# A change to a kernel

A Trainium2 kernel in raw Bass. Each change is traced through the code before it is run; then its result is given, and at the end why.

## The inputs

From the reference program:

~~~python
kernel_name = 'mk_adj_ffn_d2_adj_r2_6a599c'
~~~

The reference program's inputs, by name, type and shape:

~~~text
x: float32 [128, 128, 128]
adj: int32 [128, 128, 128]
L0_gnn_W: float32 [128, 128]
L0_gnn_a_1: float32 [128, 1]
L0_gnn_a_2: float32 [128, 1]
L0_gnn_a_12: float32 [128, 128]
L0_gnn_W_1: float32 [128, 128]
L0_gnn_W_2: float32 [128, 128]
L0_ffn_gate_w: float32 [128, 8]
L0_ffn_gate_b: float32 [8]
L0_ffn_w1: float32 [8, 128, 512]
L0_ffn_b1: float32 [8, 512]
L0_ffn_w2: float32 [8, 512, 128]
L0_ffn_b2: float32 [8, 128]
L1_gnn_W: float32 [128, 128]
L1_gnn_a: float32 [2, 128]
L1_gnn_bias: float32 [128]
L1_ffn_W_gat: float32 [128, 16]
L1_ffn_att_src: float32 [4, 4]
L1_ffn_att_dst: float32 [4, 4]
L1_ffn_b_gat: float32 [16]
L1_ffn_ln_gamma: float32 [16]
L1_ffn_ln_beta: float32 [16]
L1_ffn_W1: float32 [4, 128, 256]
L1_ffn_b1: float32 [4, 256]
L1_ffn_W2: float32 [4, 256, 128]
L1_ffn_b2: float32 [4, 128]
L1_ffn_edge_index: int32 [2, 524288]
~~~

## The kernel

This version passes the check below. Parts that the changes do not touch are left out, as marked.

~~~python
import math
from contextlib import ExitStack
import concourse.bass as bass
from concourse import mybir
ALU = mybir.AluOpType
ACT = mybir.ActivationFunctionType
F32 = mybir.dt.float32
BF16 = mybir.dt.bfloat16
I32 = mybir.dt.int32
U32 = mybir.dt.uint32
AX_X = mybir.AxisListType.X
P = 128
GRAPHS = NODES = FEAT = 128
PER = 4
GROUPS = GRAPHS // PER
WIDE = PER * FEAT
EPS = 1e-5
SLOPE = 0.2
# ... lines 19 to 45 left out
UNIT = 4
# ... lines 47 to 60 left out
def ge(engine, semaphore, value):
    if isinstance(value, int) and value <= 0:
        return
    engine.wait_ge(semaphore, value)
def across(ap, n):
    return bass.AP(ap.tensor, 0, [[0, P], [1, n]])
def live(n, total=GROUPS):
    return not isinstance(n, int) or 0 <= n < total
# ... lines 69 to 80 left out
    def __init__(self, sem, tag, stats, scratch, rstd, shift, before=None):
# ... lines 82 to 102 left out
        act.activation(self.scratch[:, 1, :], self.scratch[:, 2, :], ACT.Sqrt).then_inc(self.rooted, 1)
    def dve_behind_root(self, dve):
        s, t = self.scratch, self.stats
        dve.wait_ge(self.rooted, self.turn + 1)
        dve.reciprocal(self.rstd[:, :], s[:, 1, :]).then_inc(self.made, 1)
        dve.tensor_tensor(s[:, 0, :], t[:, :, 1], t[:, :, 4], ALU.add).then_inc(self.made, 1)
        dve.wait_ge(self.made, self.steps + 7)
        dve.scalar_tensor_tensor(self.shift[:, :], s[:, 0, :], -0.5, self.rstd[:, :], ALU.mult, ALU.mult).then_inc(self.done, 1)
class SumNorm:
    def __init__(self, sem, stats, mean, scratch, rstd, shift, squares, before=None):
        if before is None:
            self.made, self.rooted, self.done = (sem(f"norm_{n}_x0") for n in ("step", "root", "done"))
        else:
            self.made, self.rooted, self.done = before.made, before.rooted, before.done
        self.turn = 0 if before is None else before.turn + 1
        self.steps = 6 * self.turn
        self.stats, self.mean, self.scratch, self.rstd, self.shift, self.squares = stats, mean, scratch, rstd, shift, squares
    def dve_before_root(self, dve):
        s, t = self.scratch, self.stats
        last = t[:, -PER:, :]
        spread, sq = s[:, 0, 0:PER], s[:, 0, PER:2 * PER]
        dve.tensor_tensor(spread, last[:, :, 1], last[:, :, 4], ALU.subtract).then_inc(self.made, 1)
        dve.wait_ge(self.made, self.steps + 1)
        dve.scalar_tensor_tensor(sq, spread, 0.25 * FEAT, spread, ALU.mult, ALU.mult).then_inc(self.made, 1)
        dve.wait_ge(self.made, self.steps + 2)
        dve.tensor_tensor(sq, sq, last[:, :, 2], ALU.add).then_inc(self.made, 1)
        dve.wait_ge(self.made, self.steps + 3)
        dve.tensor_tensor(last[:, :, 0], sq, last[:, :, 5], ALU.add).then_inc(self.made, 1)
        dve.wait_ge(self.made, self.steps + 4)
        dve.wait_ge(self.squares, (self.turn + 1) * (t.shape[1] // PER - 1))
        dve.tensor_scalar(s[:, 2, :], t[:, :, 0], 1.0 / FEAT, EPS, ALU.mult, ALU.add).then_inc(self.made, 1)
    def act_root(self, act):
        act.wait_ge(self.made, self.steps + 5)
        act.activation(self.scratch[:, 1, :], self.scratch[:, 2, :], ACT.Sqrt).then_inc(self.rooted, 1)
    def dve_behind_root(self, dve):
        dve.wait_ge(self.rooted, self.turn + 1)
        dve.reciprocal(self.rstd[:, :], self.scratch[:, 1, :]).then_inc(self.made, 1)
        dve.wait_ge(self.made, self.steps + 6)
        dve.tensor_tensor(self.shift[:, :], self.mean, self.rstd[:, :], ALU.mult).then_inc(self.done, 1)
class Attention:
    def __init__(self, sem, layer, x, masked, stats, rstd, shift, ident, w, view, small, banks, masked_s, key_made):
        def s(name):
            return sem(f"g{layer}_{name}")
        self.first = layer == 0
        self.x, self.masked, self.stats, self.rstd, self.shift, self.ident, self.w = x, masked, stats, rstd, shift, ident, w
        self.sides = 2 if self.first else 1
        self.feat, self.featT = view(0, 2, PER, FEAT), view(1024, 2, PER, NODES)
        self.deep = 3 if self.first else 4
        self.columns = self.sides * FEAT + 1
        self.right = view(2048, self.deep, PER, self.columns)
        self.near = slice((self.sides - 1) * FEAT, self.columns)
        self.queries = view(5136, 2, PER, NODES)
        self.low, self.score = view(6160, PER, NODES), view(6672, 2, PER, NODES)
# ... lines 156 to 161 stand in the diff
        self.b_right = banks[:, 2:2 + self.sides, :].rearrange("p b i -> p (b i)").rearrange("p (v s i) -> p v s i", v=PER, s=self.sides)
        self.normed, self.turned, self.featT_s, self.asked, self.queries_s, self.righted, self.right_s = map(
            s, ("normed", "turned", "featT", "asked", "queries", "righted", "right"))
        self.scored, self.low_s, self.score_s, self.below_s, self.exped, self.probs_turned, self.probsT_s, self.out_s = map(
            s, ("scored", "low", "score", "below", "exped", "probs_turned", "probsT", "out"))
        self.shared, self.held, self.under_s, self.grown_s, self.elu, self.updated, self.stats_s = map(
            s, ("shared", "held", "under", "grown", "elu", "updated", "stats"))
        self.masked_s = masked_s
    def act_step(self, act, n, u):
            b, a, f = n + 2, n + 3, n + 4
            if live(n):
                act.wait_ge(self.probs_turned, n + 1)
                ge(act, self.out_s, n)
                act.activation(self.probsT[:, :, :], self.b_probsT[:, :, :], ACT.Copy).then_inc(self.probsT_s, 1)
            if live(b):
                act.wait_ge(self.scored, b + 1)
                ge(act, self.score_s, b)
                act.activation(self.low[:, :, :], self.b_score[:, :, :], ACT.Copy, scale=SLOPE).then_inc(self.low_s, 1)
            if live(a):
                act.wait_ge(self.turned, a + 1)
                ge(act, self.scored, a - 1)
                act.activation(self.featT[:, (u + 3) % 2, :, :], self.b_featT[:, :, :], ACT.Copy).then_inc(self.featT_s, 1)
            if live(f):
# ... lines 185 to 191 stand in the diff
                                          bias=self.below[:, (u + 2) % 2, v:v + 1])
                last.then_inc(self.exped, 1)
    def pe_step(self, pe, n, u):
            w = self.w
            b, a = n + 2, n + 3
            if live(n):
                pe.wait_ge(self.exped, n + 1)
                ge(pe, self.probsT_s, n)
                for v in range(PER):
                    last = pe.transpose(self.b_probsT[:, v, :], self.probs[:, u % 2, v, :], self.ident)
                last.then_inc(self.probs_turned, 1)
            if live(b):
                f = self.featT[:, (u + 2) % 2, :, :]
                ge(pe, self.score_s, b)
                pe.matmul(self.b_score[:, :, :], w["fill"], self.masked[:, bass.ds(b * PER, PER), :], start=True, stop=False)
                pe.wait_ge(self.featT_s, b + 1)
                pe.matmul(self.b_score[:, :, :], w["key_side"], f, start=False, stop=False)
                for v in range(PER):
                    last = pe.matmul(self.b_score[:, v, :], f[:, v, :], w["query_side"], start=False, stop=(v == PER - 1))
                last.then_inc(self.scored, 1)
            if live(a):
                pe.wait_ge(self.normed, a + 1)
                ge(pe, self.featT_s, a)
                for v in range(PER):
                    last = pe.transpose(self.b_featT[:, v, :], self.feat[:, (u + 3) % 2, v, :], self.ident)
                last.then_inc(self.turned, 1)
            if live(n):
                pe.wait_ge(self.probsT_s, n + 1)
                pe.wait_ge(self.right_s, n + 1)
                ge(pe, self.updated, n)
                for v in range(PER):
                    last = pe.matmul(self.b_near[:, v, 0:FEAT + 1], self.probsT[:, v, :], self.right[:, n % self.deep, v, self.near], start=True, stop=True)
                last.then_inc(self.out_s, 1)
            if live(a):
                f = self.featT[:, (u + 3) % 2, :, :]
                pe.wait_ge(self.featT_s, a + 1)
                ge(pe, self.right_s, a)
                for v in range(PER):
                    last = pe.matmul(self.b_right[:, v, :, :], f[:, v, :], w["other"], start=True, stop=True)
                last.then_inc(self.righted, 1)
    def act_step_first(self, act, n, u):
            m, b, a, f = n - 1, n + 2, n + 3, n + 4
            if live(b):
                act.wait_ge(self.scored, b + 1)
                ge(act, self.score_s, b)
                act.activation(self.low[:, :, :], self.b_score[:, :, :], ACT.Copy, scale=SLOPE).then_inc(self.low_s, 1)
            if live(a):
                act.wait_ge(self.turned, a + 1)
                ge(act, self.scored, a - 1)
                act.activation(self.featT[:, (u + 3) % 2, :, :], self.b_featT[:, :, :], ACT.Copy).then_inc(self.featT_s, 1)
            if live(n):
                act.wait_ge(self.probs_turned, n + 1)
                ge(act, self.out_s, n)
                act.activation(self.probsT[:, :, :], self.b_probsT[:, :, :], ACT.Copy).then_inc(self.probsT_s, 1)
            if live(m):
                act.wait_ge(self.held, m + 1)
                act.activation(self.under[:, :, :], self.out[:, :, :], ACT.Relu, scale=-1.0).then_inc(self.under_s, 1)
            if live(b):
                act.wait_ge(self.righted, b + 1)
                ge(act, self.held, b - 2)
                act.activation(self.right[:, b % self.deep, :, 0:2 * FEAT], self.b_right.rearrange("p v s i -> p v (s i)"), ACT.Copy).then_inc(self.right_s, 1)
            if live(m):
                act.wait_ge(self.under_s, m + 1)
                ge(act, self.updated, m)
                act.activation(self.grown[:, :, :], self.under[:, :, :], ACT.Exp, scale=-1.0).then_inc(self.grown_s, 1)
            if live(a):
                act.wait_ge(self.asked, a + 1)
                ge(act, self.scored, a - 1)
                act.activation(self.queries[:, (u + 3) % 2, :, :], self.b_queries[:, :, :], ACT.Identity, bias=self.w["key_side"]).then_inc(self.queries_s, 1)
            if live(f):
# ... lines 262 to 268 stand in the diff
                                          bias=self.below[:, (u + 2) % 2, v:v + 1])
                last.then_inc(self.exped, 1)
    def pe_step_first(self, pe, n, u, first, middle):
            w = self.w
            b, a = n + 2, n + 3
            if live(b):
                f = self.featT[:, (u + 2) % 2, :, :]
                ge(pe, self.score_s, b)
                pe.wait_ge(self.masked_s, b + 1)
                pe.matmul(self.b_score[:, :, :], w["fill"], self.masked[:, bass.ds(b * PER, PER), :], start=True, stop=False)
                pe.wait_ge(self.queries_s, b + 1)
                for v in range(PER):
                    pe.matmul(self.b_score[:, v, :], self.queries[:, (u + 2) % 2, v, :], f[:, v, :], start=False, stop=False)
                    last = pe.matmul(self.b_score[:, v, :], f[:, v, :], w["query_side"], start=False, stop=(v == PER - 1))
                last.then_inc(self.scored, 1)
            if live(a):
                pe.wait_ge(self.normed, a + 1)
                ge(pe, self.featT_s, a)
                ge(pe, self.queries_s, a)
                for v in range(PER):
                    last = pe.transpose(self.b_featT[:, v, :], self.feat[:, (u + 3) % 2, v, :], self.ident)
                last.then_inc(self.turned, 1)
            if live(n):
                first()
                pe.wait_ge(self.exped, n + 1)
                ge(pe, self.probsT_s, n)
                for v in range(PER):
                    last = pe.transpose(self.b_probsT[:, v, :], self.probs[:, u % 2, v, :], self.ident)
                last.then_inc(self.probs_turned, 1)
            if live(a):
                f = self.featT[:, (u + 3) % 2, :, :]
                pe.wait_ge(self.featT_s, a + 1)
                ge(pe, self.queries_s, a)
                pe.matmul(self.b_queries[:, :, :], w["bilinear"], f, start=True, stop=True).then_inc(self.asked, 1)
                ge(pe, self.right_s, a)
                for v in range(PER):
                    last = pe.matmul(self.b_right[:, v, :, :], f[:, v, :], w["other"], start=True, stop=True)
                last.then_inc(self.righted, 1)
            if live(n):
                pe.wait_ge(self.probsT_s, n + 1)
                pe.wait_ge(self.right_s, n + 1)
                ge(pe, self.held, n)
                for v in range(PER):
                    last = pe.matmul(self.b_near[:, v, 0:FEAT + 1], self.probsT[:, v, :], self.right[:, n % self.deep, v, self.near], start=True, stop=True)
                last.then_inc(self.out_s, 1)
            middle()
    def dve_held(self, dve, m):
        if not live(m):
            return
        dve.wait_ge(self.out_s, m + 1)
        dve.reciprocal(self.share[:, :].unsqueeze(2), self.b_near[:, :, FEAT:FEAT + 1]).then_inc(self.shared, 1)
        dve.wait_ge(self.shared, m + 1)
        for v in range(PER):
            if self.first:
                last = dve.scalar_tensor_tensor(self.out[:, v, :], self.b_near[:, v, 0:FEAT], self.share[:, v:v + 1], self.right[:, m % self.deep, v, 0:FEAT],
                                                ALU.mult, ALU.add)
            else:
                q = self.x[:, m * PER + v, :]
                last = dve.scalar_tensor_tensor(q, self.b_near[:, v, 0:FEAT], self.share[:, v:v + 1], q, ALU.mult, ALU.add)
        last.then_inc(self.held if self.first else self.updated, 1)
# ... lines 329 to 339 stand in the diff
        dve.wait_ge(self.righted, a + 1)
        ge(dve, self.out_s, a - 3)
        dve.tensor_tensor(self.right[:, a % 4, :, 0:FEAT], self.b_right[:, :, 0, :],
                          self.w["bias"].unsqueeze(1).to_broadcast([P, PER, FEAT]), ALU.add).then_inc(self.right_s, 1)
    def dve_updated(self, dve, m):
        if not live(m):
            return
        mine = self.x[:, m * PER:(m + 1) * PER, :]
        if self.first:
            dve.wait_ge(self.grown_s, m + 1)
            dve.scalar_tensor_tensor(self.out[:, :, :], self.grown[:, :, :], -1.0, self.out[:, :, :], ALU.add, ALU.max).then_inc(self.elu, 1)
            dve.wait_ge(self.elu, m + 1)
            dve.tensor_tensor(mine, mine, self.out[:, :, :], ALU.add).then_inc(self.updated, 1)
        if self.first and m % 8 != 7:
            return
        dve.wait_ge(self.updated, m + 1)
        bn(dve, self.stats, self.x, m).then_inc(self.stats_s, 1)
class Gate:
    def __init__(self, sem, x, updated, chunk, ident, weight, featT, b_featT, b_out, into, stats, squared):
        self.stats, self.squared, self.squares = stats, squared, sem("gate_squares")
        self.turned, self.featT_s, self.projected, self.kept = (sem(f"gate_{n}") for n in ("turned", "featT", "projected", "kept"))
        self.x, self.updated, self.chunk, self.ident, self.weight, self.into = x, updated, chunk, ident, weight, into
        self.featT, self.b_featT, self.b_out = featT, b_featT, b_out
    def pe_turn(self, pe, g):
        pe.wait_ge(self.updated, g + 1)
        ge(pe, self.featT_s, g)
        for v in range(PER):
            last = pe.transpose(self.b_featT[:, v, :], self.x[:, g * PER + v, :], self.ident)
        last.then_inc(self.turned, 1)
    def act_copy(self, act, g):
        act.wait_ge(self.turned, g + 1)
        ge(act, self.projected, g)
        act.activation(self.featT[:, :, :], self.b_featT[:, :, :], ACT.Copy).then_inc(self.featT_s, 1)
    def pe_project(self, pe, g):
        pe.wait_ge(self.featT_s, g + 1)
        ge(pe, self.kept, g)
        for v in range(PER):
            last = pe.matmul(self.b_out[:, v, :], self.featT[:, v, :], self.weight, start=True, stop=True)
        last.then_inc(self.projected, 1)
    def dve_keep(self, dve, g):
        dve.wait_ge(self.projected, g + 1)
        at = g % self.chunk * PER
        dve.tensor_scalar(self.into[:, at:at + PER, :], self.b_out[:, :, :], 1.0, None, ALU.mult).then_inc(self.kept, 1)
    def act_square(self, act, g):
        act.wait_ge(self.kept, g + 1)
        ge(act, self.squares, g - g // self.chunk)
        for v in range(PER):
            q = g * PER + v
            last = act.activation(self.squared[:, v, :], self.x[:, q, :], ACT.Square, bias=self.into[:, g % self.chunk * PER + v, EXPERTS:EXPERTS + 1],
                                  accum_out=self.stats[:, q, 0:1])
        last.then_inc(self.squares, 1)
class Projection:
    def __init__(self, sem, tag, x, rstd, shift, ident, weight, cols, into, view, banks, lo=0, turned_in=(0, 1), put_in=(2, 3)):
# ... lines 393 to 398 left out
    def act_step(self, act, n, u):
            a, f = n + 1, n + 2
            if live(a):
# ... lines 402 to 404 left out
            if live(f):
                ge(act, self.turned, f - 1)
                normalise(act, self.feat[:, u % 2, :, :], self.x, self.rstd, self.shift, f).then_inc(self.normed, 1)
    def pe_step(self, pe, n, u):
            a = n + 1
            if live(a):
# ... lines 411 to 415 left out
            if live(n):
# ... lines 417 to 424 left out
def front(nc, sem, a, x, x_in, stats, scratch, rstd, shift, masked, tab, W, fills, ident, ones, upto, row_id, wanted, counted, found,
          keys_dram, slots_dram, rows_dram, edges_dram, ids_dram, table_dram, block, ping, ids, ids_in, known, free_semaphores):
    with ExitStack() as ctx:
# ... lines 428 to 442 left out
        banks = ctx.enter_context(nc.psum_tensor("banks", [P, 8, 512], F32))
# ... lines 444 to 455 left out
        att0 = Attention(sem, 0, x, masked, stats, rstd, shift, ident,
# ... lines 457 to 482 left out
        gate = Gate(sem, x, att0.updated, GATED, ident, gate_w[:, :], of(spare, 1024, PER, NODES),
# ... lines 484 to 486 left out
        for c in range(CHUNKS):
            cols = slice(c * ROWS, (c + 1) * ROWS)
            x0_norms.append(SumNorm(sem, stats[:, cols, :], logits[:, :, EXPERTS], scratch[:, :, cols], rstd[:, cols], shift[:, cols], gate.squares,
                                    x0_norms[-1] if c else None))
        route, less, exped, chosen_s, ranked, placed, ordered, routed = (sem(f"route_{n}") for n in (
            "step", "less", "exp", "chosen", "ranked", "placed", "order", "done"))
        LAG, CHUNK = 12, GROUPS // 4
        gat = Projection(sem, "gat", x, rstd, shift, ident, gat_w[:, :], TAB, tab, view, banks, 4112, (1, 1), (3, 3))
        gat_norms = []
        for c in range(GROUPS // CHUNK):
            cols = slice(c * CHUNK * PER, (c + 1) * CHUNK * PER)
            gat_norms.append(Norm(sem, "gat", stats[:, cols, :], scratch[:, :, cols], rstd[:, cols], shift[:, cols], gat_norms[-1] if c else None))
        gnn1_norms = []
        for c in range(GROUPS // CHUNK):
            cols = slice(c * CHUNK * PER, (c + 1) * CHUNK * PER)
            gnn1_norms.append(Norm(sem, "gnn1", stats[:, cols, :], scratch[:, :, cols], rstd[:, cols], shift[:, cols], gnn1_norms[-1] if c else None))
        ROOTED_AT, BEHIND_AT = {1: 1, 9: 2, 17: 3}, {1: 1, 9: 2, 17: 3}
        tabled = sem("tabled")
        sent_normed, sent = sem("sent_normed"), (sem("sent_even"), sem("sent_odd"))
        STEPS = EXPERTS * SLOT_GROUPS
        w1, w2 = view(0, 2, HIDDEN), view(1024, 2, HC, FEAT)
        RING = 5
        rows = [view(7168 + k * PER * SLOT, PER, SLOT) for k in range(RING)]
        rowsT, hid, res = view(9768, 2, WIDE), view(2048, 2, HC, WIDE), view(6144, 2, PER, FEAT)
        b_rowsT = banks[:, 0, :].rearrange("p (r i) -> p r i", r=PER)
        b_hid, b_res = banks[:, 1:4, :], banks[:, 4:6, :].rearrange("p u (r i) -> p u r i", r=PER)
        w_in, res_out = ((sem(f"x0_{n}_even"), sem(f"x0_{n}_odd")) for n in ("w", "out"))
        rows_in = [sem(f"x0_rows{k}") for k in range(RING)]
        rows_turned, rowsT_s, hid_mm, hid_s, res_mm, res_s = (sem(f"x0_{n}") for n in ("turned", "rowsT", "hid_mm", "hid", "res_mm", "res"))
        slots_v = slots_dram.rearrange("(k p r) d -> k p r d", p=P, r=PER)
        tokens_v = rows_dram.rearrange("(b i) d -> i b d", i=NODES)
        token_s, marked, unwritten = sem("x0_token"), sem("marked"), sem("unwritten")
        got = view(9232, 2, PER, FEAT)
        came, added, got_stats = (sem("got_even"), sem("got_odd")), sem("got_added"), sem("got_stats")
        BATCH, SEARCH, FETCHED = 8, 8, 7
        def rank_views():
            free = from_to["sorted"][1]
            def part_of(lo, *shape):
                names = "abcd"[:len(shape)]
                return free[:, lo:lo + math.prod(shape)].rearrange(f"p ({' '.join(names)}) -> p {' '.join(names)}", **dict(zip(names, shape)))
            hot_node = free[:, 0:BATCH * P].bitcast(BF16).rearrange("p (u c j) -> p u c j", u=2, c=BATCH)
            hot_graph = free[:, BATCH * P:3 * BATCH * P].bitcast(BF16).rearrange("p (u c j) -> p u c j", u=2, c=BATCH)
            lo = 3 * BATCH * P
            return (hot_node, hot_graph, part_of(lo, 3 * P), part_of(lo + 3 * P, 3 * P).bitcast(I32), part_of(lo + 6 * P, 2, FAN),
                    part_of(lo + 7 * P, 2, FAN).bitcast(I32))
        held, whole, below = (adjacent[:, c, 0:2 * P].bitcast(F32) for c in range(3))
        held_v = held.rearrange("p (q m) -> p q m", m=MATES)
        b_held, b_upto, b_whole = banks[:, 0, 0:2 * P], banks[:, 1, 0:P], banks[:, 2, 0:P]
        span_s, rank, hot, counted_s, summed, ranked_s = (sem(f"rank_{n}") for n in ("span", "step", "hot", "counted", "summed", "done"))
        flat_adj = adjacent[:, :, :].rearrange("p c f -> p (c f)").bitcast(F32)
        in_arena = view(10256, 4, SEARCH, FAN)
        in_masks = flat_adj[:, SEARCH * FAN:4 * SEARCH * FAN].rearrange("p (u c f) -> p u c f", u=3, c=SEARCH)
        fetched = [in_arena[:, u, :, :] for u in range(4)] + [in_masks[:, u, :, :] for u in range(3)]
        before = flat_adj[:, 0:SEARCH * FAN].rearrange("p (c f) -> p c f", c=SEARCH)
        fetched_s, compared, looked = [sem(f"fetched{u}") for u in range(FETCHED)], sem("compared"), sem("looked")
        early = [att0.normed, att0.turned, att0.featT_s, att0.asked, att0.queries_s, att0.righted, att0.right_s, att0.scored, att0.low_s, att0.score_s,
                 att0.below_s, att0.exped, att0.probs_turned, att0.probsT_s, att0.out_s, att0.shared, att0.held, att0.under_s, att0.grown_s, att0.elu,
                 att0.updated, att0.stats_s, gate.turned, gate.featT_s, gate.projected, gate.kept, gate.squares, route, less, exped, chosen_s, ranked, placed, ordered, routed,
                 half_ready, turned, copied, rows_turned, rowsT_s, hid_mm, hid_s, res_mm, *rows_in, *w_in, sent_normed, *sent]
        HALF, BLOCKS = COLS // 2, COLS // P
        HALVED = 4
        TURNS_AFTER = {0: (0, 1, 2, 3), 9: (4,), 10: (5, 6, 7), 19: (8,), 20: (9, 10, 11), 29: (12,), 30: (13,), 31: (14,), 32: (15,), 41: (16,),
                       42: (17,), 43: (18,), 44: (19,), 53: (20,), 54: (21,), 56: (22,), 57: (23,), 66: (24,), 67: (25,), 69: (26,), 71: (27,)}
        from_to = {}
        REPEAT = 16
        key, spread_a, spread_b = (view(k * COLS, COLS).bitcast(I32) for k in range(3))
        KEY_PARTS = ((spread_a, 2 * MATES * NODES * (UNITS - 1) << LOG_NODES), (spread_b, 2 * NODES << 6),
                     (spread_a, NODE_BIT << 16), (spread_b, 3 * NODE_BIT << LOG_NODES))
        def clears(table):
            return -(-(math.prod(table.shape) // P) // (CLEAR * REPEAT))
        def clear(sp, table, done):
            flat = table.rearrange("(p r) d -> p (r d)", p=P)
            width = math.gcd(flat.shape[1], CLEAR)
            for c in range(clears(table)):
                part = flat[:, c * CLEAR * REPEAT:min((c + 1) * CLEAR * REPEAT, flat.shape[1])].rearrange("p (r w) -> p r w", w=width)
                sp.dma_start(part, zeros[:, 0:width].unsqueeze(1).to_broadcast(list(part.shape))).then_inc(done, 16)
        @block.vector
        def _(dve):
            steps = [0]
            def step(ins):
                ins.then_inc(made, 1)
                steps[0] += 1
            def join():
                dve.wait_ge(made, steps[0])
            def link(ins):
                step(ins)
                join()
            def mirrored(a, b, c):
                va = a[:, :].rearrange("p (m t c) -> p m t c", t=2, c=c)
                vb = b[:, :].rearrange("p (m t c) -> p m t c", t=2, c=c)
                for t, op in ((0, ALU.min), (1, ALU.max)):
                    step(dve.tensor_tensor(vb[:, :, t, :], va[:, :, 0, :], va[:, :, 1, ::-1], op))
                join()
            def upwards(a, b, c):
                va = a.rearrange("p (m t c) -> p m t c", t=2, c=c)
                vb = b.rearrange("p (m t c) -> p m t c", t=2, c=c)
                for t, op in ((0, ALU.min), (1, ALU.max)):
                    step(dve.tensor_tensor(vb[:, :, t, :], va[:, :, 0, :], va[:, :, 1, :], op))
                join()
            def across_halves(a, b, q):
                cols = slice(q * HALF // 2, (q + 1) * HALF // 2)
                va, vb = a[:, :].rearrange("p (t c) -> p t c", t=2), b[:, :].rearrange("p (t c) -> p t c", t=2)
                for t, op in ((0, ALU.min), (1, ALU.max)):
                    step(dve.tensor_tensor(vb[:, t, cols], va[:, 0, cols], va[:, 1, cols], op))
            def sort():
                a, b = ping, pong
                link(dve.tensor_scalar(b[:, :], a[:, :], sense[:, 0:1], None, ALU.mult))
                a, b = b, a
                for k in range(1, LOG_COLS):
                    mirrored(a, b, 1 << (k - 1))
                    a, b = b, a
                    yield "row"
                    for j in range(k - 2, -1, -1):
# ... lines 600 to 670 left out
            link(dve.memset(att0.right[:, :, :, 2 * FEAT:2 * FEAT + 1], 1.0))
# ... lines 672 to 674 left out
            dve.tensor_reduce(gat_w[:, GAT:TAB], att_part[:, :, :].rearrange("p a (h e) -> p (a h) e", h=HEADS), AX_X, ALU.add).then_inc(gat_made, 1)
            advance(4)
            asked = [0]
            def link2(ins):
                ins.then_inc(route, 1)
                asked[0] += 1
                dve.wait_ge(route, asked[0])
            def wide(ap):
                return ap.unsqueeze(2).to_broadcast([P, ROWS, EXPERTS])
            def choose(c):
                L = logits[:, :, 0:EXPERTS]
                dve.wait_ge(x0_norms[c].done, c + 1)
                link2(dve.tensor_tensor(L, L, wide(x0_norms[c].rstd), ALU.mult))
                link2(dve.tensor_tensor(L, L, gate_b[:, :].unsqueeze(1).to_broadcast([P, ROWS, EXPERTS]), ALU.add))
                link2(dve.tensor_reduce(best[:, :], L, AX_X, ALU.max))
                dve.tensor_tensor(work[:, :, :], L, wide(best[:, :]), ALU.subtract).then_inc(less, 1)
                dve.wait_ge(less, c + 1)
                link2(dve.scalar_tensor_tensor(L, work[:, :, :], 0.0, order[:, :].unsqueeze(1).to_broadcast([P, ROWS, EXPERTS]), ALU.is_equal, ALU.mult))
                link2(dve.tensor_reduce(first_of[:, :], L, AX_X, ALU.max))
                if c:
                    link2(dve.tensor_copy(taken[:, :, 0:1], ahead[:, :, ROWS:ROWS + 1]))
                link2(dve.tensor_tensor(taken[:, :, 1:ROWS + 1].rearrange("p e n -> p n e"), L, wide(first_of[:, :]), ALU.is_equal))
                flat = "p e n -> p (e n)"
                dve.tensor_tensor_scan(ahead[:, :, :].rearrange(flat), resets[:, :, :].rearrange(flat), taken[:, :, :].rearrange(flat), 0.0,
                                       ALU.mult, ALU.add).then_inc(chosen_s, 1)
            def place(c):
                cols = slice(c * ROWS, (c + 1) * ROWS)
                dve.wait_ge(exped, c + 1)
                link2(dve.tensor_reduce(prob[:, :], grown[:, :, :], AX_X, ALU.add))
                link2(dve.reciprocal(prob[:, :], prob[:, :]))
                dve.wait_ge(ranked, c + 1)
                dve.tensor_tensor(work[:, :, :], b_place[:, :, :].rearrange("p e n -> p n e"), taken[:, :, 1:ROWS + 1].rearrange("p e n -> p n e"),
                                  ALU.mult).then_inc(placed, 1)
                dve.wait_ge(placed, c + 1)
                link2(dve.tensor_reduce(best[:, :], work[:, :, :], AX_X, ALU.add))
                link2(dve.tensor_scalar(base[:, :], first_of[:, :], -float(CAPACITY), float(EXPERTS * CAPACITY - 1), ALU.mult, ALU.add))
                link2(dve.tensor_scalar(kept[:, :], best[:, :], float(CAPACITY), None, ALU.is_le))
                link2(dve.scalar_tensor_tensor(base[:, :], best[:, :], float(CAPACITY), base[:, :], ALU.min, ALU.add))
                link2(dve.tensor_tensor(mark[:, cols, 1], prob[:, :], kept[:, :], ALU.mult))
                link2(dve.tensor_scalar(kept[:, :], kept[:, :], -float(1 << 20), float(1 << 20), ALU.mult, ALU.add))
                link2(dve.tensor_tensor(base[:, :], base[:, :], kept[:, :], ALU.add))
                link2(dve.tensor_copy(send[:, cols], base[:, :]))
                dve.sem_inc(routed, 1)
            dve.wait_ge(gate_in, 32)
            dve.wait_ge(gate_summed, 1)
            dve.scalar_tensor_tensor(gate_w[:, 0:EXPERTS], b_centre_gate, -1.0 / FEAT, gate_w[:, 0:EXPERTS], ALU.mult, ALU.add).then_inc(gate_centred, 1)
            dve.memset(gate_w[:, EXPERTS:EXPERTS + 1], -1.0 / FEAT).then_inc(gate_centred, 1)
            for n in range(-2, LAST_OF[-1] + 3):
                if n - 1 in PROJECTED:
                    g = PROJECTED[n - 1]
                    if g == 0:
                        dve.wait_ge(ordered, 6)
                        link2(dve.tensor_copy(order[:, :], order_i[:, :]))
                        dve.tensor_copy(mark[:, :, 0], mark_i[:, :]).then_inc(marked, 1)
                    gate.dve_keep(dve, g)
                    dve.wait_ge(gate.kept, g + 1)
                att0.dve_held(dve, n - 1)
                att0.dve_scores(dve, n + 2)
                if n - 1 in LAST_OF:
                    x0_norms[LAST_OF.index(n - 1)].dve_behind_root(dve)
                    choose(LAST_OF.index(n - 1))
                if n - 2 in LAST_OF:
                    place(LAST_OF.index(n - 2))
                advance(2 if n > GATED and n % 2 == 0 and n <= GROUPS else 1)
                att0.dve_updated(dve, n - 1)
                if n in LAST_OF:
                    dve.wait_ge(att0.stats_s, LAST_OF.index(n) + 1)
                    x0_norms[LAST_OF.index(n)].dve_before_root(dve)
            def combine(n):
                dve.wait_ge(came[n % 2], 16 * (n // 2 + 1))
                mine = x[:, n * PER:(n + 1) * PER, :]
                dve.tensor_tensor(mine, mine, got[:, n % 2, :, :], ALU.add).then_inc(added, 1)
                dve.wait_ge(added, n + 1)
                bn(dve, stats, x, n).then_inc(got_stats, 1)
            for level in range(LEVELS):
                step(dve.tensor_scalar(signs[:, level, :], ident, sense[:, 7 + level:8 + level], None, ALU.mult))
            join()
            for _ in sorter:
                pass
            joined = 0
            dve.sem_inc(sorted_s, 1)
            table, tiles = from_to["sorted"]
            hot_node, hot_graph, span, span_i, part, part_i = rank_views()
            tiles_u = tiles[:, :].bitcast(U32)
            link(dve.tensor_copy(coarse[:, :], table[:, 0:COLS:FAN]))
            step(dve.tensor_scalar(part_i[:, 0, :], coarse[:, :].bitcast(I32), LOG_NODES, MATES - 1, ALU.logical_shift_right, ALU.bitwise_and))
            step(dve.tensor_scalar(part_i[:, 1, :], coarse[:, :].bitcast(I32), LOG_NODES + 7, 8 * NODES - MATES, ALU.logical_shift_right, ALU.bitwise_and))
            join()
            link(dve.tensor_tensor(part_i[:, 1, :], part_i[:, 1, :], part_i[:, 0, :], ALU.bitwise_or))
            link(dve.tensor_scalar(part_i[:, 0, :], coarse[:, :].bitcast(I32), LOG_NODES + 1, NODES - 1, ALU.logical_shift_right, ALU.bitwise_and))
            link(dve.tensor_copy(part[:, :, :], part_i[:, :, :]))
            dve.wait_ge(span_s, 1)
            link(dve.tensor_copy(span[:, :], span_i[:, :]))
            for c in range(FAN // BATCH):
                ge(dve, counted_s, c - 1)
                cols = slice(c * BATCH, (c + 1) * BATCH)
                dve.tensor_tensor(hot_node[:, c % 2, :, :], span[:, 0:P].unsqueeze(1).to_broadcast([P, BATCH, P]),
                                  part[:, 0, cols].unsqueeze(2).to_broadcast([P, BATCH, P]), ALU.is_equal).then_inc(hot, 1)
                dve.tensor_tensor(hot_graph[:, c % 2, :, :], span[:, P:3 * P].unsqueeze(1).to_broadcast([P, BATCH, 2 * P]),
                                  part[:, 1, cols].unsqueeze(2).to_broadcast([P, BATCH, 2 * P]), ALU.is_equal).then_inc(hot, 1)
            link(dve.memset(att1.right[:, :, :, FEAT:FEAT + 1], 1.0))
            dve.wait_ge(counted_s, FAN // BATCH)
            dve.tensor_copy(held[:, :], b_held).then_inc(rank, 1)
            dve.wait_ge(summed, 2)
            rows_f = found[:, 1, :]
            below_0, below_1 = below[:, 0:P], below[:, P:2 * P]
            link(dve.tensor_copy(whole[:, 0:P], b_whole))
            link(dve.tensor_tensor_scan(below_0, ones[:, 0:1].to_broadcast([P, P]), whole[:, 0:P], 0.0, ALU.mult, ALU.add))
            link(dve.tensor_tensor(below_0, below_0, whole[:, 0:P], ALU.subtract))
            link(dve.tensor_tensor(below_0, below_0, held_v[:, :, 1], ALU.subtract))
            link(dve.tensor_tensor(below_1, below_0, b_upto, ALU.add))
            link(dve.tensor_tensor(below_0, below_1, held_v[:, :, 0], ALU.subtract))
            link(dve.tensor_scalar(rows_f, below[:, :], -1.0, 0.0, ALU.add, ALU.max))
# ... lines 788 to 796 left out
            def search():
# ... lines 798 to 804 left out
                dve.tensor_reduce(counts[:, cols], before[:, :, :], AX_X, ALU.add).then_inc(looked, 1)
                dve.wait_ge(looked, n + 1)
            for n in range(-3, GROUPS + 1):
# ... lines 808 to 830 left out
                if n == CHUNK + 6:
# ... lines 832 to 834 left out
                    link(dve.tensor_reduce(counted, tiles[:, :], AX_X, ALU.add))
# ... lines 836 to 891 left out
        def _(pe):
# ... lines 893 to 909 left out
            for n in range(-3, LAST_OF[-1] + 2):
                turned_now, projected_now = PROJECTED.get(n + 1), PROJECTED.get(n)
                def first():
# ... lines 913 to 918 left out
                att0.pe_step_first(pe, n, n % 4, first, middle)
# ... lines 920 to 986 left out
        def _(act):
# ... lines 988 to 1011 left out
            for n in range(-4, LAST_OF[-1] + 3):
# ... lines 1013 to 1016 left out
                att0.act_step_first(act, n, n % 4)
# ... lines 1018 to 1021 left out
                for c in range(CHUNKS):
                    if n == LAST_OF[c] + 1:
                        act.wait_ge(less, c + 1)
                        act.activation(grown[:, :, :], work[:, :, :], ACT.Exp).then_inc(exped, 1)
# ... lines 1026 to 1076 left out
        def _(pool):
# ... lines 1078 to 1095 left out
            for n in range(GROUPS):
                if n == GROUPS - GATED:
                    pool.wait_ge(att0.out_s, GROUPS)
# ... lines 1099 to 1126 left out
def edges_and_experts1(nc, sem, a, x, rstd, shift, node, found, counted, source_ids, row_id, table_dram, edges_dram, out, ident, ones, block, ping, ids, rows, ids_in, rows_in, known, tabled, tables):
# ... lines 1128 to 1130 left out
    with ExitStack() as ctx:
# ... lines 1132 to 1140 left out
        reached, through, plan_f = sb("reached", [P, UNITS]), sb("through", [P, 4]), sb("plan_f", [P, 4])
# ... lines 1142 to 1154 left out
        mean, var, root, half, first = (sb(f"gat_{n}", [P, UNIT]) for n in ("mean", "var", "root", "half", "first"))
        s4, one, rank, w_taken = (sb(n, [P, UNIT, E]) for n in ("s4", "gates", "rank", "w_taken"))
        equals, ahead, earlier = sb("equals", [P, UNIT, E, E]), sb("ahead", [P, UNIT, E, E]), sb("earlier", [P, E, E])
# ... lines 1158 to 1170 left out
        step_s, scored, exped, gap_s, gap_exped = (sem(f"w_{n}") for n in ("step", "scored", "exped", "gap", "gap_exped"))
# ... lines 1172 to 1189 left out
        def _(dve):
# ... lines 1191 to 1205 left out
            link(dve.tensor_reduce(most[:, :], pair_degree[:, :], AX_X, ALU.max), "most")
# ... lines 1207 to 1227 left out
            link(dve.tensor_reduce(flag[:, 0:1], b_most, AX_X, ALU.max))
# ... lines 1229 to 1231 left out
            link(dve.tensor_reduce(flag[0:1, 2:3], reached[0:1, 0:UNITS - 1], AX_X, ALU.add))
# ... lines 1233 to 1235 left out
            for k in range(4):
                link(dve.tensor_scalar(reached[:, :], b_due, turn_f[:, k:k + 1], None, ALU.is_le))
                link(dve.tensor_reduce(through[:, k:k + 1], reached[:, :], AX_X, ALU.add))
# ... lines 1239 to 1261 left out
            link(dve.scalar_tensor_tensor(S, S, SLOPE, S, ALU.mult, ALU.max))
            dve.wait_ge(consts_in, 64)
            link(dve.tensor_tensor(C, to, last_node[:, GAT:ROW].unsqueeze(1).to_broadcast([P, GRAPHS, HEADS]), ALU.add))
            link(dve.scalar_tensor_tensor(C, C, SLOPE, C, ALU.mult, ALU.max))
# ... lines 1266 to 1298 left out
            def turn(came, unit, theirs, after):
# ... lines 1300 to 1319 left out
                step(dve.scalar_tensor_tensor(flat, flat, SLOPE, flat, ALU.mult, ALU.max))
# ... lines 1321 to 1326 left out
                step(dve.tensor_reduce(newtop[:, :, :], by_head, AX_X, ALU.max))
# ... lines 1328 to 1335 left out
                dve.tensor_scalar(top[:, mine, :], newtop[:, :, :], 1.0, None, ALU.mult).then_inc(scored, 1)
                take(dve, exped, 2)
# ... lines 1338 to 1343 left out
                step(dve.tensor_reduce(sums[:, :, :], by_head, AX_X, ALU.add))
# ... lines 1345 to 1348 left out
                step(dve.tensor_reduce(got[:, :, :], msg[:, :, :, :].rearrange("p t k c -> p t c k"), AX_X, ALU.add))
# ... lines 1350 to 1358 left out
                then(dve.tensor_reduce(mean[:, :], A, AX_X, ALU.add))
                then(dve.scalar_tensor_tensor(A, per16(mean[:, :]), 1.0 / GAT, A, ALU.mult, ALU.subtract))
                then(dve.tensor_tensor(B, A, A, ALU.mult))
                then(dve.tensor_reduce(var[:, :], B, AX_X, ALU.add))
# ... lines 1363 to 1372 left out
                then(dve.tensor_reduce(s4[:, :, :], A.rearrange("p n (h e) -> p n e h", h=HEADS), AX_X, ALU.add))
# ... lines 1374 to 1377 left out
                step(dve.tensor_reduce(first[:, :], s4[:, :, :], AX_X, ALU.max))
                settle()
                dve.tensor_tensor(w_taken[:, :, :], s4[:, :, :], per4(first[:, :]), ALU.subtract).then_inc(gap_s, 1)
                then(dve.tensor_tensor(equals[:, :, :, :], equals[:, :, :, :], earlier[:, :, :].unsqueeze(1).to_broadcast(FACES), ALU.mult))
                then(dve.tensor_tensor(ahead[:, :, :, :], ahead[:, :, :, :], equals[:, :, :, :], ALU.add))
                then(dve.tensor_reduce(rank[:, :, :], ahead[:, :, :, :], AX_X, ALU.add))
                take(dve, gap_exped, 1)
                then(dve.scalar_tensor_tensor(one[:, :, :], rank[:, :, :], 1.5, w_taken[:, :, :], ALU.is_lt, ALU.mult))
                then(dve.tensor_reduce(first[:, :], one[:, :, :], AX_X, ALU.add))
                then(dve.reciprocal(first[:, :], first[:, :]))
                step(dve.tensor_tensor(one[:, :, :], one[:, :, :], per4(first[:, :]), ALU.mult))
# ... lines 1389 to 1484 left out
        def _(act):
# ... lines 1486 to 1497 left out
            def turn(mine, before):
# ... lines 1499 to 1511 left out
                take(act, scored, 1)
                act.activation(sc[:, :, :, :], sc[:, :, :, :], ACT.Exp).then_inc(exped, 1)
                act.activation(fade[:, :, :], fade[:, :, :], ACT.Exp).then_inc(exped, 1)
# ... lines 1515 to 1567 left out
def build(nc, a, out):
# ... lines 1569 to 1574 left out
    with ExitStack() as top:
# ... lines 1576 to 1594 left out
        with ExitStack() as ctx:
# ... lines 1596 to 1635 left out
            def _(dve):
# ... lines 1637 to 1650 left out
                for layer, fill in enumerate((-9e15, -1e12)):
                    dve.tensor_scalar(fills[:, layer, :], ident[:, :], fill / SLOPE, None, ALU.mult)
# ... lines 1653 to 1715 left out
~~~

## The check

Each version is built for the chip and then run in the instruction-level simulator with its race detector on. The run must end, and the outputs must be finite and agree with the reference within bounds. A version can fail by a data race, a semaphore race, a deadlock, NaN or inf, wrong values, a read of memory that it has not written, or a refusal by the build. The simulator fills memory that was never written with NaN and refuses most reads of bytes that still belong to an earlier tile. The race detector takes semaphore waits and drains, with what follows from them, as order. Queue order serves between TensorE's matmuls and transposes, except in the row-tile case below; on another engine it does not order a compute instruction's write after an earlier compute instruction's read, whatever the distance. It also counts as data races, when nothing orders them, two engines on one PSUM bank and 32-partition quadrant, reads included; two matmuls from different row tiles of one tiling mode into one bank and quadrant; and two Pool instructions in which different Q7 cores both read or both write the same 16 partitions, the cores being counted from each operand's start partition. A wait on an engine's compute instruction covers its earlier compute instructions. Most reads of SBUF or PSUM bytes last written under another tensor's name are refused, padding included.

## Change 1, to the kernel above

~~~diff
--- before.py
+++ after.py
@@ -156,6 +156,7 @@
         self.probs, self.probsT = view(7696, 2, PER, NODES), view(8720, PER, NODES)
         self.out, self.under, self.grown = view(9232, PER, FEAT), view(9744, PER, FEAT), view(10256, PER, FEAT)
         self.below, self.share = small[:, 0:2 * PER].rearrange("p (u v) -> p u v", u=2), small[:, 2 * PER:3 * PER]
+        self.raw = small[:, 3 * PER:4 * PER]
         self.b_featT, self.b_queries, self.b_probsT, self.b_score = (
             banks[:, k, :].rearrange("p (v i) -> p v i", v=PER) for k in (0, 0, 4, 5))
         self.b_near = banks[:, 6:8, :].rearrange("p b (w i) -> p (b w) i", w=2)
@@ -185,7 +186,8 @@
                 ge(act, self.turned, f - 1)
                 normalise(act, self.feat[:, (u + 4) % 2, :, :], self.x, self.rstd, self.shift, f).then_inc(self.normed, 1)
             if live(b):
-                act.wait_ge(self.below_s, b + 1)
+                act.wait_ge(self.below_s, 2 * (b + 1))
+                act.wait_ge(self.score_s, b + 1)
                 ge(act, self.probs_turned, b - 1)
                 for v in range(PER):
                     last = act.activation(self.probs[:, (u + 2) % 2, v, :], self.score[:, (u + 2) % 2, v, :], ACT.Exp,
@@ -262,7 +264,8 @@
                 ge(act, self.turned, f - 1)
                 normalise(act, self.feat[:, (u + 4) % 2, :, :], self.x, self.rstd, self.shift, f).then_inc(self.normed, 1)
             if live(b):
-                act.wait_ge(self.below_s, b + 1)
+                act.wait_ge(self.below_s, 2 * (b + 1))
+                act.wait_ge(self.score_s, b + 1)
                 ge(act, self.probs_turned, b - 1)
                 for v in range(PER):
                     last = act.activation(self.probs[:, (u + 2) % 2, v, :], self.score[:, (u + 2) % 2, v, :], ACT.Exp,
@@ -329,11 +332,14 @@
     def dve_scores(self, dve, b):
         if not live(b):
             return
+        dve.wait_ge(self.scored, b + 1)
+        dve.tensor_reduce(self.raw[:, :], self.b_score[:, :, :], AX_X, ALU.max, negate=True).then_inc(self.below_s, 1)
+        dve.wait_ge(self.below_s, 2 * b + 1)
+        ge(dve, self.exped, b - 1)
+        dve.scalar_tensor_tensor(self.below[:, b % 2, :], self.raw[:, :], SLOPE, self.raw[:, :], ALU.mult, ALU.min).then_inc(self.below_s, 1)
         dve.wait_ge(self.low_s, b + 1)
-        ge(dve, self.exped, b - 1)
         dve.tensor_tensor(self.score[:, b % 2, :, :], self.b_score[:, :, :], self.low[:, :, :], ALU.max).then_inc(self.score_s, 1)
-        dve.wait_ge(self.score_s, b + 1)
-        dve.tensor_reduce(self.below[:, b % 2, :], self.score[:, b % 2, :, :], AX_X, ALU.max, negate=True).then_inc(self.below_s, 1)
+        dve.wait_ge(self.below_s, 2 * b + 2)
     def dve_biased(self, dve, a):
         if not live(a):
             return
~~~

### Trace

1. The diff, hunk by hunk.
- Hunk 1: new name `self.raw = small[:, 3 * PER:4 * PER]`, columns 12 to 15 of `small`, shape [128, 4].
- Hunk 2 (`act_step`): the wait before the `Exp` goes from `below_s >= b + 1` to `below_s >= 2 * (b + 1)`, and `score_s >= b + 1` is added.
- Hunk 3 (`act_step_first`): the same two waits.
- Hunk 4 (`dve_scores`): a new `tensor_reduce` reads `b_score` (PSUM bank 5) into `raw` after `scored >= b + 1`; a new `scalar_tensor_tensor` writes `below[:, b % 2, :]` from `raw`; `exped >= b - 1` moves above it; the old reduce of `score` and its wait on `score_s` go; `below_s` is raised twice per group; a closing wait `below_s >= 2 * b + 2` is added.

2. Width of `small`. `below` takes columns 0 to 7, `share` 8 to 11, `raw` 12 to 15. The allocation of `small` is in left-out lines, so its width and any other user of columns 12 to 15 cannot be checked. `raw` is written by the reduce before the first read, behind `dve.wait_ge(self.below_s, 2 * b + 1)`, so an unwritten read does not arise from the printed lines.

3. Arithmetic. Old: `below = -max(max(s, 0.2 s))` along the row. New: `raw = -max(s)`, then `below = min(0.2 * raw, raw)`. With row maximum 5: `raw = -5`, `min(-1, -5) = -5`. With row maximum -5: `raw = 5`, `min(1, 5) = 1`, and the old value is `-max(-5, -1) = 1`. The leaky function rises monotonically, so the maximum commutes with it. The values agree up to rounding, and the bias cancels in the division by the ones column through `share`.

4. Counts on `below_s`. Both increments come from VectorE.
- b = 0: reduce gives 1, wait for 1, the `scalar_tensor_tensor` gives 2, closing wait for 2; ScalarE waits for 2.
- b = 1: 3 and 4; ScalarE waits for 4.
- b = 15: 31 and 32; ScalarE waits for 32.
- b = 31: 63 and 64; ScalarE waits for 64.
The wait between the two increments fixes their order, and the closing wait separates the groups. Each value can be met by one increment only.

5. Reuse of `raw` and `below`. Does the reduce of b + 1 overwrite `raw` while the `scalar_tensor_tensor` of b reads it? `dve.wait_ge(self.below_s, 2 * b + 2)` ends group b, which orders it. Does the write of `below[:, b % 2, :]` run over the `Exp` of b - 2? `ge(dve, self.exped, b - 1)` precedes it: for b = 2 it needs `exped >= 1`, the `Exp` of group 0, same slot. The same wait still precedes the write of `score[:, b % 2]`, which is later in the function.

6. The removed wait `dve.wait_ge(self.score_s, b + 1)`. It ordered the old reduce's read of `score` after the write; `below_s`, raised by that reduce behind the `tensor_tensor`, implied that `score` was written, and both its increments now stand above the `tensor_tensor`. ScalarE now waits on `score_s >= b + 1` itself before reading `score`. TensorE's rewrite of `b_score` for b + 1 waits `ge(pe, self.score_s, b + 1)`; that increment belongs to the `tensor_tensor` issued after the reduce, which had finished at `below_s >= 2 * b + 1`. ScalarE's rewrite of `low` has `ge(act, self.score_s, b)`. These three dependencies remain covered.

7. Operand legality. The reduce is a VectorE read of fp32 PSUM, shape [128, 4, 128] over X into [128, 4], one PSUM input. The `scalar_tensor_tensor` has both inputs in SBUF from partition 0. Both forms are legal for VectorE.

8. Deadlock. `scored >= b + 1` was already implied by `low_s >= b + 1`, since ScalarE waits on `scored` before the copy. ScalarE's two new waits for group b are met by VectorE instructions that need only `scored`, `low_s` of b (issued earlier in the same ScalarE step) and `exped` of b - 2. The wait graph has no new cycle.

9. Bank 5, readers. `b_score = banks[:, 5, :]`, all 128 partitions, so all four quadrants. After TensorE's `last.then_inc(self.scored, 1)` there are now three readers:
- ScalarE: `act.wait_ge(self.scored, b + 1)`, `ge(act, self.score_s, b)`, then `act.activation(self.low[:, :, :], self.b_score[:, :, :], ACT.Copy, scale=SLOPE).then_inc(self.low_s, 1)`.
- VectorE, new: `dve.wait_ge(self.scored, b + 1)`, then `dve.tensor_reduce(self.raw[:, :], self.b_score[:, :, :], ...)`.
- VectorE, old: `tensor_tensor` into `score`, behind `dve.wait_ge(self.low_s, b + 1)`, so after ScalarE's read.
Is the new reduce ordered against ScalarE's copy? In the old code VectorE touched the bank only after `low_s`. The new reduce stands above that wait.

10. Test at b = 0, layer 0 (n = -2). ScalarE before the copy: `scored >= 1`; `ge(act, self.score_s, 0)` returns without a wait. It has no wait on `below_s` until the end of the step, so the copy is not behind the reduce. VectorE at n = -2: `att0.dve_held(dve, -3)` is not live, then `att0.dve_scores(dve, 0)` waits on `scored >= 1` only. The printed setup waits, `gate_in` and `gate_summed`, are raised outside the attention loop. The `PROJECTED` branch at n - 1 = -3 would need `gate.projected`, which follows `att0.updated`; that cannot precede the first scores, since `updated` depends on them. So the reduce is not behind the copy of group 0 either. Both reads of bank 5 are released by the same increment.

11. Later trips, in case an indirect chain orders them. At step n, `dve_held(n - 1)` waits `out_s >= n`, raised by TensorE at its step n - 1 after `probsT_s >= n`, from ScalarE's step n - 1. In that step ScalarE copied `low` for group n + 1, not n + 2. For n = 13 (b = 15) the chain covers the copy of group 14 only. `dve_updated(n - 2)` of the previous trip waits on `grown_s`, also from ScalarE's step n - 1. In the other direction `score_s >= b` covers the reduce of b - 1 only. For n = 29 (b = 31) the picture is the same. In layer 1, `act_step` copies `low` with the same two waits and `dve_scores` is shared; the VectorE loop body around it is left out.

12. The rule. The check counts two engines on one PSUM bank and quadrant as a data race, reads included. The Trainium skill, "PSUM — Partial Sum Buffer", states that a ScalarE read and a VectorE read of the same bank and quadrant collide, raise an error, and return mostly wrong data; it advises guarding by bank and quadrant, not by address. The two reads here cover the whole bank on every quadrant.

13. Weighing. Counts, slot reuse, arithmetic and legality close in steps 3 to 8. The width of `small` is unseen and carries no verdict. The unordered pair on bank 5, the new `tensor_reduce` and ScalarE's copy into `low`, has no semaphore order on any schedule and is met at group 0 of layer 0. The forecast is a failure by data race, as a PSUM bank conflict on `b_score`.

Verdict before the run: it fails with a data race (chance of passing: 4 in 100).

### Result

The version failed with a data race.

~~~text
PsumBankConflict: PSUM bank conflict (core 0): DVE READ(banks) and the earlier Activation READ(banks) both use PSUM bank 5, partitions 0-31, and nothing orders them: the earlier instruction is Activation instruction #16 and engine DVE is only synchronized with Activation instructions through #11.
Prior Instruction I-8995 : ACT Activation wait:S[g0_scored]>=1 out=[dt.float32@arena_set+6160:[[12416, 128], [1, 512]]] in=[dt.float32@banks_set+2560:[[4096, 128], [1, 512]], 0, 0.2, 0] func=ActivationFunctionType.Copy  update:S[g0_low]++1
Current Instruction I-334 : DVE TensorReduce wait:S[g0_scored]>=1 out=[dt.float32@att_small_set+12:[[16, 128], [1, 4]]] in=[dt.float32@banks_set+2560:[[4096, 128], [128, 4], [1, 128]]] op=AluOpType.max axis=AxisListType.X negate=True  update:S[g0_below]++1
~~~

## Trying a fix

Steps 9 to 12 found this: Activation #16 is the `low` copy raising `g0_low`; DVE's `g0_below` reduce shares bank 5 but waits only on `g0_scored`, leaving DVE synchronized through #11. Moving the `low_s` wait above the reduce orders both layers through shared `dve_scores`, without new cross-engine waits.

~~~diff
--- before.py
+++ after.py
@@ -333,10 +333,9 @@
         if not live(b):
             return
-        dve.wait_ge(self.scored, b + 1)
+        dve.wait_ge(self.low_s, b + 1)
         dve.tensor_reduce(self.raw[:, :], self.b_score[:, :, :], AX_X, ALU.max, negate=True).then_inc(self.below_s, 1)
         dve.wait_ge(self.below_s, 2 * b + 1)
         ge(dve, self.exped, b - 1)
         dve.scalar_tensor_tensor(self.below[:, b % 2, :], self.raw[:, :], SLOPE, self.raw[:, :], ALU.mult, ALU.min).then_inc(self.below_s, 1)
-        dve.wait_ge(self.low_s, b + 1)
         dve.tensor_tensor(self.score[:, b % 2, :, :], self.b_score[:, :, :], self.low[:, :, :], ALU.max).then_inc(self.score_s, 1)
         dve.wait_ge(self.below_s, 2 * b + 2)
~~~

`low_s >= b + 1` follows the copy, which itself waited on `scored`, so both VectorE reads come after it; the next copy waits on `score_s >= b + 1`, behind both. The maximum still comes from `b_score`. No count changes and the wait stands where the original had it, so no new cycle. The 16-column row in the message holds `raw`. What remains is an unseen user of columns 12 to 15 or of `below_s`. Chance of passing: 88 in 100.

The patched version passed the check.

The run confirms that `low_s` ahead of the reduce orders the readers of bank 5 in both layers; the patched version was not run on a chip. The patch cures the fault with no order beyond what the bank needs. It fixes the copy as the first reader, so the reduce can no longer run ahead of it. The maximum still comes from `b_score`, and `below` is still made before `score`.

## Why change 1 failed

The rule is the check's: two engines on one PSUM bank and quadrant conflict, reads included. The Trainium skill, "PSUM — Partial Sum Buffer", agrees: a ScalarE read overlapping a VectorE read there raises a collision error and returns mostly wrong data, so on the chip values read can be wrong when the two overlap. Before the change, VectorE read the bank only behind `dve.wait_ge(self.low_s, b + 1)`, and its old reduce read `score` in SBUF.

The trace in hindsight. Steps 9 and 10 decided it, and they hold. Step 2 left the width of `small` open; the message shows row step 16, so columns 12 to 15 lie inside it. Other users of those columns remain unseen, though the patched version passed with `raw` there. Step 10 rested partly on left-out lines (`PROJECTED`, where `gate_in` and `gate_summed` are raised, the setup before the loop); the message confirms that nothing there ordered the pair. The failing run stopped in layer 0, so step 11's reading of layer 1 was not tested in the failing form; the patched version keeps the new reduce in both layers and passed.

To carry over. When a PSUM read is moved above a wait, or a second engine becomes a reader of a matmul result, list every engine that touches that bank and quadrant and check that semaphore waits or drains order each pair of accesses from two engines. Two readers on different engines released by the same producer increment are not ordered by it, and read against read counts.
